# A change to a kernel

A Trainium2 kernel in raw Bass. Each change is traced through the code before it is run; then its result is given, and at the end why.

## The inputs

From the reference program:

~~~python
kernel_name = 'mk_conv_seq_d4_conv_nchw256_r4_002b4e'
~~~

The reference program's inputs, by name, type and shape:

~~~text
x: float32 [8, 64, 24, 24]
L0_conv_w_off: float32 [27, 64, 3, 3]
L0_conv_b_off: float32 [27]
L0_conv_w_dcn: float32 [64, 64, 3, 3]
L0_conv_b_dcn: float32 [64]
L0_conv_gamma: float32 [64]
L0_conv_beta: float32 [64]
L0_conv_running_mean: float32 [64]
L0_conv_running_var: float32 [64]
L1_conv_w_off: float32 [27, 64, 3, 3]
L1_conv_b_off: float32 [27]
L1_conv_w_conv: float32 [64, 64, 3, 3]
L1_conv_b_conv: float32 [64]
L1_conv_gamma: float32 [64]
L1_conv_beta: float32 [64]
L1_conv_run_mean: float32 [64]
L1_conv_run_var: float32 [64]
L2_conv_w1: float32 [64, 64, 3, 3]
L2_conv_w2: float32 [64, 64, 3, 3]
L2_conv_w_mask: float32 [1, 64, 1, 1]
L2_conv_b_mask: float32 [1]
L3_conv_w_q_right: float32 [1, 64]
L3_conv_w_v_right: float32 [32, 64]
L3_conv_w_up: float32 [64, 32]
L3_conv_b_up: float32 [64]
L3_conv_w_q_left: float32 [32, 64]
L3_conv_w_v_left: float32 [32, 64]
L3_conv_cr_wq: float32 [8, 64]
L3_conv_cr_bq: float32 [8]
L3_conv_cr_wk: float32 [8, 64]
L3_conv_cr_bk: float32 [8]
L3_conv_cr_wv: float32 [64, 64]
L3_conv_cr_bv: float32 [64]
L3_conv_gamma: float32 [1]
~~~

## The kernel

This version passes the check below. Parts that the changes do not touch are left out, as marked.

~~~python
import itertools
from contextlib import ExitStack
import numpy as np
from concourse import bass, mybir
ALU = mybir.AluOpType
ACT = mybir.ActivationFunctionType
AX = mybir.AxisListType.X
F32 = mybir.dt.float32
F16 = mybir.dt.float16
B, C, H, W = 8, 64, 24, 24
HW = H * W
PAIRS = B // 2
HP, WP = H + 2, W + 2
HALF = HW // 2
HR = H // 2
TAPS = 9
EPS = 1e-5
SIDE = 8
NT = H // SIDE
TILES = NT * NT
SCALE16 = 1024.0
REACH = (2, 1)
REACH_MARGIN = 0.01
GUARD = 8
G = 4
NG = H // G
GP = G * W
CQ = 8
# ... lines 29 to 38 left out
    first = max(0, cy * SIDE - REACH[l] - shift)
    last = min(H, cy * SIDE + SIDE + REACH[l] - shift)
# ... lines 41 to 52 left out
        self.sem = ctx.enter_context(nc.semaphore(name))
# ... lines 54 to 58 left out
class Ring:
# ... lines 60 to 65 left out
        for u, (item, _, _) in enumerate(items):
            total[u % n] += fills(item)
            self.place[item] = (u % n, total[u % n])
        self.before = {item: items[u - n][0] if u >= n else None for u, (item, _, _) in enumerate(items)}
        self.last = {u % n: item for u, (item, _, _) in enumerate(items)}
        assert len(self.place) == len(items)
        self.full = [Signal(nc, ctx, f"{name}{t}_full", total[t]) for t in range(n)]
    def tile(self, item):
        return self.tiles[self.place[item][0]]
# ... lines 75 to 80 left out
    def may_fill(self, i, item):
        if self.before[item] is None:
            return self.read[self.last[self.place[item][0]]][0](i, 0)
        return self.emptied(i, self.before[item])
# ... lines 85 to 97 left out
    for item in PREPARE:
# ... lines 99 to 101 left out
        elif item in kinds:
# ... lines 103 to 109 left out
def build(nc, a, out):
    ctx = ExitStack()
    with ctx:
        def sb(name, shape, dt=F32):
            return ctx.enter_context(nc.sbuf_tensor(name, shape, dt))
# ... lines 115 to 120 left out
        work_t = [ctx.enter_context(nc.psum_tensor(f"work{s}_ps", [128, 2, 512], F32)) for s in range(2)]
        att_t = [ctx.enter_context(nc.psum_tensor(f"att{s}_ps", [128, 512], F32)) for s in range(2)]
        ysum = ctx.enter_context(nc.psum_tensor("ysum", [128, 2, 512], F32))
        const = {n: sb(f"{n}_sb", list(v.shape), v.dtype) for n, v in a.items() if n != "x"}
        woff, boff, wdcn, bn = const["woff"], const["boff"], const["wdcn"], const["bn"]
        grid, unit, selp, sely, selx, part = (const[n] for n in ("grid", "unit", "selp", "sely", "selx", "part"))
        bnw = sb("bnw", [128, 2, 4])
        zero16 = sb("zero16", [128, 512], F16)
        xd = [sb(f"xd{n}", [128, 2, HW]) for n in range(2)]
        xpad = [sb(f"xpad{n}", [128, HP, WP]) for n in range(3)]
        hpad = sb("hpad", [128, HP, WP])
        mpad = sb("mpad", [128, HP, WP])
        coords = sb("coords", [96, HW])
        msk = sb("msk", [96, HW])
        off16 = sb("off16", [128, GUARD + HW + GUARD], F16)
        mask16 = sb("mask16", [128, GUARD + HW + GUARD], F16)
# ... lines 137 to 144 stand in the diff
        shared = sb("shared", [128, HP * W + 3 * HW])
        hmax = shared[:, 0:HP * W].rearrange("p (h w) -> p h w", w=W)
        dil, lgt, lgd = (shared[:, HP * W + n * HW:HP * W + (n + 1) * HW] for n in range(3))
        relu1 = dil
        c2 = lgd
        x3 = sb("x3", [128, HW])
        pl = [sb(f"pl{n}", [128, HW]) for n in range(2)]
        small = sb("small", [128, 24])
        reach = sb("reach", [64, 2, 32])
        wide = sb("wide", [1, 2], mybir.dt.int32)
        ublk = sb("ublk", [128, 128])
        xt = [sb(f"xt{n}", [128, HW]) for n in range(2)]
        xt.append(xt[0])
        xcol = x3[:]
        qs = sb("qs", [128, NG, GP])
        kraw = sb("kraw", [128, NG * W])
        ks = sb("ks", [128, NG, 4, W])
        vs = sb("vs", [GP, 2, NG, 128])
# ... lines 163 to 169 stand in the diff
        ow = pl
        mix = ow[0]
        ares = [xt[0], xt[1], sb("ares", [128, HW])]
        share = ares[2]
# ... lines 174 to 176 left out
        other_borders = ctx.enter_context(nc.semaphore("borders_set"))
# ... lines 178 to 180 left out
        x1_padded = sig("x1_padded", 4)
# ... lines 182 to 192 left out
        hatx_hi = sig("hatx_hi", 6)
# ... lines 194 to 198 left out
        wide_read = ctx.enter_context(nc.semaphore("wide_read"))
# ... lines 200 to 288 left out
        work = Ring(nc, ctx, "work", work_t, items, fills=lambda item: 4 if item[0] == "z" else 1)
# ... lines 290 to 301 left out
        att = Ring(nc, ctx, "att", att_t, items)
        n_first, n_const = len(FIRST), len(const) - len(FIRST)
        block = ctx.enter_context(nc.Block())
        NMX, SUM, RCP, XS, XR, CTX, SE, SA, SR, XM, XA, AVG, U, BUPN = 0, 2, 4, 6, 7, 8, 9, 10, 11, 12, 13, 14, 15, 16
# ... lines 306 to 317 left out
        def at(view, start, dims):
            return bass.AP(view.tensor, view.offset + start, [view.ap[0]] + [list(d) for d in dims])
        def y_summed(i, l):
            return prod_used(i, l * TAPS * 8)
        def half_rows(cy, l, ky):
            first, last = row_window(l, ky, cy)
# ... lines 324 to 337 left out
        def _(sp):
# ... lines 339 to 363 left out
        def z_copy(i, eng, copy, signal, l, t):
            item = ("z", l, t)
            eng.wait_ge(*work.filled(i, item))
            copy(zt[:, t, :].rearrange("p (j n) -> p j n", j=2),
                 work.tile(item)[:, :, 0:HALF]).then_inc(signal.sem, 1)
# ... lines 369 to 372 left out
        def n_x(l):
            return NT * H * width(l)
# ... lines 375 to 377 left out
        def _(pool):
            nc.gpsimd.memset(xpad[0][:], 0.0).then_inc(s_border, 1)
# ... lines 380 to 383 left out
            def convolve(i, between):
# ... lines 385 to 391 left out
                for l in range(2):
                    if l == 1:
                        pool.wait_ge(*x1_padded(i, 4))
                        for s in range(2):
                            copy(in_tiles(xd[1][s * C:(s + 1) * C, s, :]),
                                 by_tile(xpad[1][s * C:(s + 1) * C])).then_inc(xd1_ready.sem, 1)
                        pool.wait_ge(*xd1_ready(i, 2))
                    between(l * STEPS_PER_LAYER)
                    for kind, t in preparation(between, l, "ym"):
                        k = l * 3 + t
                        if kind == "y":
                            n, hat, hat16 = n_y(l, t), hatf_y[k % 2], haty[t]
                            pool.wait_ge(*haty_f(i, k + 1))
# ... lines 405 to 411 stand in the diff
            def attend(i, part, x=0):
                if part == "qkv":
                    pool.wait_ge(*xt_ready(i, max(2, x + 1)))
# ... lines 415 to 417 left out
                if part == "log":
# ... lines 419 to 423 left out
                    p_b = by_image(pr, 1).unsqueeze(2).broadcast_to([GP, 2 * NG, G, W])
                    k_b = const["blk"][:].unsqueeze(1).broadcast_to([GP, 2 * NG, G, W])
                    nc.gpsimd.tensor_tensor(pb[:, 1], p_b, k_b, ALU.mult).then_inc(pb_ready[1].sem, 1)
            run(pool, convolve, attend)
        @block.scalar
        def _(act):
# ... lines 430 to 436 stand in the diff
                for l in range(2):
                    act.wait_ge(*y_summed(i, l))
                    between(l * STEPS_PER_LAYER)
                    for kind, t in preparation(between, l, ("z", "y", "x", "exp", "mask")):
# ... lines 441 to 444 left out
                        if kind == "exp":
# ... lines 446 to 450 left out
                            nc.scalar.activation(msk[64:96, :], msk[64:96, :], ACT.Ln, bias=1.0).then_inc(mask_step.sem, 1)
# ... lines 452 to 454 left out
                        if kind == "y":
                            hat = hatf_y[k % 2]
                            n = n_y(l, t)
                            act.wait_ge(*work.filled(i, ("y", l, t)))
# ... lines 459 to 465 stand in the diff
                                                 scale=-SCALE16).then_inc(haty_f.sem, 1)
                        if kind == "x":
                            hat = hatf_x[k % 2]
                            n = n_x(l)
                            act.wait_ge(*work.filled(i, ("x", l, t)))
                            act.wait_ge(*hatx_done(i, max(0, k - 1)))
                            nc.scalar.activation(two(hat, n), work.tile(("x", l, t))[0:96, :, 0:n // 2],
# ... lines 473 to 476 left out
                    for k in range(TAPS):
                        item = ("hx", l, k)
                        n = n_x(l)
                        act.wait_ge(*work.filled(i, item))
                        act.wait_ge(*prod_ready(i, (l * TAPS + max(0, k - 2)) * NT))
                        nc.scalar.copy(hx[k % 3][:, 0:n].rearrange("p (x h n) -> p h x n", x=NT, h=2),
                                       work.tile(item)[:, :, 0:n // 2].rearrange("p h (x n) -> p h x n", x=NT)).then_inc(hx_ready.sem, 1)
                        between(step_tap(l, k))
                    act.wait_ge(*y_summed(i, l + 1))
                    for j in range(2):
                        for s in range(2):
# ... lines 488 to 490 left out
                            nc.scalar.activation(dst, grid3(ysum[j * C:(j + 1) * C, s, 0:HALF]), ACT.Relu,
                                                 bias=bnw[own, l, 3:4], scale=bnw[own, l, 2:3]).then_inc((x1_padded, y_read)[l].sem, 1)
            def softmax_exp(i, n, name):
                for h in range(2):
                    item = (name, h)
                    act.wait_ge(*att.filled(i, item))
                    nc.scalar.copy(pl[n][:, h * HALF:(h + 1) * HALF], att.tile(item)[:, 0:HALF]).then_inc(pl_ready[n].sem, 1)
# ... lines 498 to 500 left out
            def attend(i, part, x=0):
# ... lines 502 to 505 left out
                if part == "scale":
                    act.wait_ge(*att.filled(i, ("scale",)))
                    nc.scalar.activation(small[:, SE:SE + 1], att.tile(("scale",))[:, 0:1], ACT.Exp,
                                         bias=small[:, BUPN:BUPN + 1], scale=-1.0).then_inc(sc_exp.sem, 1)
# ... lines 510 to 512 left out
                    nc.scalar.activation(pl[1][:], pl[1][:], ACT.Ln, bias=1.0).then_inc(pp_step.sem, 1)
                    act.wait_ge(*pp_step(i, 2))
                    nc.scalar.activation(pl[1][:], pl[1][:], ACT.Exp, scale=-1.0).then_inc(pp_gate.sem, 1)
                if part == "qkv":
                    act.wait_ge(*att.filled(i, ("k", x)))
                    nc.scalar.activation(kraw[:], att.tile(("k", x))[:, 0:NG * W],
                                         ACT.Identity, bias=const["bk"][:, 0:1]).then_inc(k_raw.sem, 1)
                    for d in range(2):
                        for h in range(2):
                            item = ("v", x, d, h)
                            act.wait_ge(*att.filled(i, item))
                            nc.scalar.copy(vs[:, d, 3 * h:3 * h + 3, :],
                                           att.tile(item)[0:GP, 0:384].rearrange("p (g c) -> p g c", g=3)).then_inc(v_ready.sem, 1)
# ... lines 526 to 531 left out
                if part == "gap":
# ... lines 533 to 539 left out
                    nc.scalar.activation(share[:], share[:], ACT.Ln, bias=1.0).then_inc(g_step.sem, 1)
                if part == "turn":
                    for j in range(3):
                        item = ("p", x, 1, j)
                        act.wait_ge(*att.filled(i, item))
                        nc.scalar.copy(pt[:, 1, 4 * j:4 * j + 4, :],
                                       att.tile(item)[0:GP, 0:384].rearrange("p (g c) -> p g c", g=4)).then_inc(pt_ready[1].sem, 1)
                if part == "out":
                    act.wait_ge(*g_log(i, x + 1))
                    nc.scalar.activation(share[:], share[:], ACT.Exp).then_inc(g_ready.sem, 1)
                    for d in range(2):
                        for h in range(2):
# ... lines 552 to 558 left out
                            nc.scalar.activation(dst, src, ACT.Identity, bias=const["bv"][:, 0:1]).then_inc(o_ready.sem, 1)
            run(act, convolve, attend)
        @block.vector
        def _(dve):
# ... lines 563 to 569 stand in the diff
            v.tensor_scalar(bnw[:, :, 0], bn[:, :, 4], EPS, None, ALU.add).then_inc(s_bn, 1)
            dve.wait_ge(s_bn, 2)
            v.reciprocal(bnw[:, :, 0], bnw[:, :, 1]).then_inc(s_bn, 1)
            dve.wait_ge(s_bn, 3)
            v.tensor_tensor(bnw[:, :, 2], bnw[:, :, 0], bn[:, :, 1], ALU.mult).then_inc(s_bn, 1)
            dve.wait_ge(s_bn, 4)
            v.tensor_tensor(bnw[:, :, 1], bn[:, :, 0], bn[:, :, 3], ALU.subtract).then_inc(s_bn, 1)
            dve.wait_ge(s_bn, 5)
            v.tensor_tensor(bnw[:, :, 1], bnw[:, :, 1], bnw[:, :, 2], ALU.mult).then_inc(s_bn, 1)
            dve.wait_ge(s_bn, 6)
            v.tensor_tensor(bnw[:, :, 3], bnw[:, :, 1], bn[:, :, 2], ALU.add).then_inc(s_bn, 1)
# ... lines 581 to 587 stand in the diff
                ky, kx = divmod(k, 3)
                r0, r1 = row_window(l, ky, cy)
                n = width(l)
                bank, first = spread_at(l, ky, cy)
                out_view = prod[k % 2][cy][:, 0:NT * (r1 - r0) * n].rearrange("p (x r n) -> p x r n", x=NT, n=n)
                return v.tensor_tensor(out_view,
                                       at(work.tile(("hy", l, k))[:, bank, :], first + column(l, kx, 0)[0],
                                          [(SIDE, NT), (W, r1 - r0), (1, n)]),
# ... lines 596 to 611 left out
            def convolve_wide(i, l):
# ... lines 613 to 615 left out
                runs = dve.snap(wide_runs)
                batch = 0
                for h in range(2):
                    for k, c in itertools.product(range(3), range(NT)):
# ... lines 620 to 631 stand in the diff
                        if cy == 0:
                            for cx in range(NT):
                                v.tensor_copy(hx[0][:, cx * HALF:(cx + 1) * HALF], work_t[cx // 2][:, cx % 2, 0:HALF])
                            v.drain()
                        for cx in range(NT):
                            last = v.tensor_tensor(prod[0][cx][:, 0:HALF], work_t[1][:, 1, 0:HALF],
                                                   hx[0][:, cx * HALF:(cx + 1) * HALF], ALU.mult)
                        last.then_inc(wide_read, 1)
            def convolve(i, between):
                for l in range(2):
                    if l == 1:
                        w(x1_padded(i, 4))
                        for s in range(2):
                            v.tensor_copy(in_tiles(xd[1][(1 - s) * C:(2 - s) * C, s, :]),
                                          by_tile(xpad[1][s * C:(s + 1) * C])).then_inc(xd1_moved.sem, 1)
# ... lines 647 to 656 left out
                    v.tensor_copy(off16[0:64, GUARD:GUARD + HW], coords[0:64, :]).then_inc(offs_hi.sem, 1)
# ... lines 658 to 663 left out
                    for kind, t in preparation(between, l, ("z", "m", "log", "mask", "reach")):
# ... lines 665 to 682 left out
                        if kind == "mask":
                            w(mask_ready(i, l + 1))
                            v.tensor_scalar(mask16[64:96, GUARD:GUARD + HW], coords[64:96, :], MASK_SCALE, None,
                                            ALU.mult).then_inc(mask_hi.sem, 1)
                            w(mask_hi(i, l + 1))
                            v.scalar_tensor_tensor(out=mask16[96:128, GUARD:GUARD + HW], in0=coords[64:96, :], scalar=MASK_SCALE,
                                                   in1=mask16[64:96, GUARD:GUARD + HW],
                                                   op0=ALU.mult, op1=ALU.subtract).then_inc(mask_lo.sem, 1)
                        if kind == "m":
                            n = n_x(l)
                            k = l * 3 + t
                            item = ("m", l, t)
                            hat = hatf_x[k % 2]
                            w(work.filled(i, item))
                            w(hatx_f(i, k + 1))
# ... lines 698 to 704 stand in the diff
                    names = [f"dve_{name}_{nc.next_id()}" for name in ("wide", "narrow", "joined")]
                    is_wide = dve.value_load(wide[0:1, l:l + 1], min_val=0, max_val=1)
                    dve.br_cond(is_wide == 0, names[1], names[0]).branch_hint(hint)
# ... lines 708 to 727 left out
                v.tensor_tensor(rows(xpad[2], 0, H), rows(xpad[1], 0, H), grid3(relu1), ALU.add).then_inc(x2_ready.sem, 1)
                w(work.filled(i, ("gate",)))
                v.tensor_scalar(halves(lgt), work.tile(("gate",))[:, :, 0:HALF], const["bm"][:, 0:1], None,
                                ALU.add).then_inc(lgt_ready.sem, 1)
# ... lines 732 to 745 left out
                for h in range(2):
                    w(work.filled(i, ("conv1",)) if h else first_half(i, 3))
                    v.scalar_tensor_tensor(out=rows(hpad, h * HR, (h + 1) * HR),
                                           in0=grid3(work.tile(("conv1",))[:, h, 0:HALF]), scalar=0.0,
                                           in1=grid3(dil[:, h * HALF:(h + 1) * HALF]),
                                           op0=ALU.max, op1=ALU.mult).then_inc(h_ready.sem, 1)
                w(gate_ready(i, 1))
                for h in range(2):
                    w(work.filled(i, ("conv2",)) if h else first_half(i, 4))
                    v.scalar_tensor_tensor(out=grid3(c2[:, h * HALF:(h + 1) * HALF]),
                                           in0=grid3(work.tile(("conv2",))[:, h, 0:HALF]), scalar=0.0,
                                           in1=rows(mpad, h * HR, (h + 1) * HR),
                                           op0=ALU.max, op1=ALU.mult).then_inc(c2_relu.sem, 1)
                w(c2_relu(i, 2))
                v.tensor_tensor(grid3(c2), grid3(c2), rows(mpad, 0, H), ALU.mult).then_inc(c2_gated.sem, 1)
# ... lines 761 to 770 left out
            def attend(i, part, x=0):
# ... lines 772 to 779 left out
                    v.tensor_scalar(ublk[:], const["oneb"][:], small[:, U:U + 1], None, ALU.mult).then_inc(ublk_ready.sem, 1)
                if part == "pixel":
# ... lines 782 to 787 left out
                    v.tensor_tensor(small[:, XR:XR + 1], small[:, XS:XS + 1], small[:, RCP:RCP + 1],
                                    ALU.mult).then_inc(xs_ready.sem, 1)
                    softmax_max(i, 1)
                if part == "ctx":
# ... lines 792 to 796 left out
                    v.tensor_scalar(pl[1][:], pl[1][:], small[:, RCP + 1:RCP + 2], None, ALU.mult).then_inc(pp_ready.sem, 1)
                if part == "scale":
# ... lines 799 to 803 left out
                    v.tensor_scalar(xt[0][:], x3[:], small[:, SR:SR + 1], None, ALU.mult).then_inc(xt_ready.sem, 1)
                    w(pp_gate(i, 1))
                    v.tensor_tensor(xt[1][:], x3[:], pl[1][:], ALU.mult).then_inc(xt_ready.sem, 1)
                if part == "qkv":
# ... lines 808 to 815 left out
                    v.tensor_tensor(ks[:], kraw[:].rearrange("p (g v) -> p g v", g=NG).unsqueeze(2).broadcast_to([128, NG, 4, W]),
                                    const["kblk"][:].unsqueeze(1).broadcast_to([128, NG, 4, W]),
                                    ALU.mult).then_inc(k_ready.sem, 1)
                flat = es[:].rearrange("p g b v -> p (g b) v")
                probs = pr[:].rearrange("p g b v -> p (g b) v")
                if part == "energy":
                    for h in range(2):
                        item = ("e", x, h)
                        w(att.filled(i, item))
                        v.tensor_tensor(es[:, 3 * h:3 * h + 3].rearrange("p g b v -> p g (b v)"),
                                        att.tile(item)[0:GP, 0:HALF].rearrange("p (g n) -> p g n", g=3),
                                        const["emask"][:].unsqueeze(1).broadcast_to([GP, 3, 4 * W]), ALU.add).then_inc(e_ready.sem, 1)
# ... lines 828 to 837 left out
                if part == "log":
# ... lines 839 to 841 left out
                    v.tensor_tensor(probs, probs, st[:, 4, :].unsqueeze(2).broadcast_to([GP, 4 * NG, W]),
                                    ALU.mult).then_inc(p_norm.sem, 1)
                    w(p_norm(i, x + 1))
                    v.tensor_tensor(pb[:, 0], by_image(pr, 0).unsqueeze(2).broadcast_to([GP, 2 * NG, G, W]),
                                    const["blk"][:].unsqueeze(1).broadcast_to([GP, 2 * NG, G, W]),
# ... lines 847 to 853 stand in the diff
                        item = ("d", x, h)
                        w(att.filled(i, item))
                        v.tensor_copy(gap[:, h * HALF:(h + 1) * HALF], att.tile(item)[:, 0:HALF]).then_inc(d_ready.sem, 1)
                if part == "turn":
                    for j in range(3):
                        item = ("p", x, 0, j)
                        w(att.filled(i, item))
                        v.tensor_copy(pt[:, 0, 4 * j:4 * j + 4, :],
                                      att.tile(item)[0:GP, 0:384].rearrange("p (g c) -> p g c", g=4)).then_inc(pt_ready[0].sem, 1)
# ... lines 863 to 865 left out
                if part == "mix":
# ... lines 867 to 870 left out
                    v.tensor_tensor(mix[:], mix[:], share[:], ALU.mult).then_inc(m_mul.sem, 1)
# ... lines 872 to 874 left out
                    v.scalar_tensor_tensor(out=ares[x][:], in0=mix[:], scalar=const["gamma"][:, 0:1], in1=xt[x][:],
                                           op0=ALU.mult, op1=ALU.add).then_inc(a_ready.sem, 1)
# ... lines 877 to 879 left out
            run(dve, convolve, attend)
        @block.tensor
        def _(pe):
# ... lines 883 to 891 stand in the diff
            pe.reg_mov(wide_runs, 0)
            def conv(i, item, weights, src, m, inputs):
                w(work.may_fill(i, item))
                for h in range(2):
                    w(inputs[h])
                    for k in range(TAPS):
                        r = k // 3 + h * HR
                        last = mm(work.tile(item)[0:m, h, 0:HALF], weights[:, k, :],
                                  src[:, r:r + HR, k % 3:k % 3 + W], start=(k == 0), stop=(k == TAPS - 1))
                    if h == 0:
                        last.then_inc(first_half.sem, 1)
                last.then_inc(work.full_sem(item), 1)
            def spread_x(i, l, k):
# ... lines 905 to 909 left out
                for h in range(2):
                    last = mm(work.tile(item)[:, h, 0:n], selx[:, ky, :], hatx[kx][:, h * n:(h + 1) * n], start=True, stop=True)
                last.then_inc(work.full_sem(item), 1)
            def spread_y(i, l, k, cys):
# ... lines 914 to 919 left out
                for cy in cys:
                    r0, r1 = row_window(l, ky, cy)
                    n = (r1 - r0) * W
                    first = sum(e - f for f, e in row_windows(l, ky)[:cy]) * W
                    bank, c0 = spread_at(l, ky, cy)
                    last = mm(work.tile(item)[:, bank, c0:c0 + n], sely[:, kx, :], haty[ky][:, first:first + n],
                              start=True, stop=True, skip_group_check=True)
                last.then_inc(work.full_sem(item) if 1 in cys else hy_first.sem, 1)
            def add_up(l, k, cys):
# ... lines 929 to 933 left out
                for cx in range(NT):
                    c0, ca, cb = column(l, kx, cx)
                    for cy, j, a0, a1 in jobs:
                        r0, r1 = row_window(l, ky, cy)
                        for s in range(2):
                            own = slice(s * C, (s + 1) * C)
                            last = mm(at(ysum[j * C:(j + 1) * C, s, :], (a0 - j * HR) * W + ca, [(W, a1 - a0), (1, cb - ca)]),
                                      zt[own, NT * cy + cx, k * C:(k + 1) * C],
                                      at(prod[k % 2][cy][own, :], (cx * (r1 - r0) + a0 - r0) * n + ca - c0,
                                         [(n, a1 - a0), (1, cb - ca)]),
# ... lines 944 to 949 stand in the diff
                w(hx_ready(i, (l + 1) * TAPS))
                def coordinates(tile, select, src, first, h):
                    return mm(tile, select, src[first:128, GUARD + h * HALF:GUARD + (h + 1) * HALF], start=True, stop=True)
                for h in range(2):
                    for k, c in itertools.product(range(3), range(NT)):
                        if batch:
                            w((wide_read, runs * WIDE_BATCHES + batch))
                        coordinates(work_t[0][0:96, 0, 0:HALF], selp[:, 3 * k + c, :], off16, 0, h).then_inc(wide_full, 1)
                        batch += 1
                    for k, c in itertools.product(range(3), range(NT)):
                        w((wide_read, runs * WIDE_BATCHES + batch))
                        coordinates(work_t[0][0:96, 0, 0:HALF], selp[:, 9 + 3 * k + c, :], off16, 0, h)
                        coordinates(work_t[0][0:96, 1, 0:HALF], selp[64:128, 18 + k, :], mask16, 64, h).then_inc(wide_full, 1)
                        batch += 1
                    for k, cy in itertools.product(range(TAPS), range(NT)):
# ... lines 965 to 974 left out
                        pe.nop(nofuse=True)
                        for cx in range(NT):
                            for s in range(2):
                                own = slice(s * C, (s + 1) * C)
                                last = mm(ysum[h * C:(h + 1) * C, s, 0:HALF], zt[own, NT * cy + cx, k * C:(k + 1) * C],
                                          prod[0][cx][own, 0:HALF], start=False, stop=True, skip_group_check=True)
                                if h == 1 and k == TAPS - 1 and cy == NT - 1 and cx == NT - 1:
                                    last.then_inc(prod_used.sem, TAPS * 4)
# ... lines 983 to 988 stand in the diff
                        w((loaded, 16 * n_const))
                    between(l * STEPS_PER_LAYER)
                    hint = pe.mark_branch_hint_location()
                    for kind, t in preparation(between, l, "zyxm"):
                        item = (kind, l, t)
                        tile = work.tile(item)
                        if kind == "z":
                            if t == 0:
                                if l == 0:
                                    w(x_loaded(i, 64))
                                else:
                                    w(xd1_ready(i, 2))
                                    w(xd1_moved(i, 2))
                            w(work.may_fill(i, item))
                            pe.nop(nofuse=True)
                            for s in range(2):
                                for j in range(2):
                                    own = slice(j * C, (j + 1) * C)
# ... lines 1007 to 1012 stand in the diff
                            w(coords_ready(i, l + 1))
                            first, half = 0, n_y(l, t) // 2
                            for cy, (r0, r1) in enumerate(row_windows(l, t)):
                                end = first + (r1 - r0) * W
                                for b in range(2):
# ... lines 1018 to 1024 stand in the diff
                            w(coords_ready(i, l + 1))
# ... lines 1026 to 1041 stand in the diff
                        w(x1_padded(i, 4))
# ... lines 1043 to 1048 stand in the diff
                    w(reach_flag(i, l + 1))
                    pe.nop(nofuse=True)
                    names = [f"pe_{name}_{nc.next_id()}" for name in ("wide", "narrow", "joined")]
                    is_wide = pe.value_load(wide[0:1, l:l + 1], min_val=0, max_val=1)
                    pe.br_cond(is_wide == 0, names[1], names[0]).branch_hint(hint)
                    with nc.body(names[0], valid_engines=[pe.engine]):
                        for k in range(TAPS):
                            pe.sem_inc(hy_first.sem, 1)
                            pe.sem_inc(work.full_sem(("hy", l, k)), 1)
# ... lines 1058 to 1063 left out
                    with nc.body(names[1], valid_engines=[pe.engine]):
                        spread_y(i, l, 0, (0, 2))
                        spread_y(i, l, 0, (1,))
                        for k in range(TAPS):
# ... lines 1068 to 1072 left out
                            if k + 1 < TAPS:
                                spread_y(i, l, k + 1, (1,))
                            w(prod_ready(i, (l * TAPS + k) * NT + 3))
                            add_up(l, k, (1,))
# ... lines 1077 to 1082 stand in the diff
                    last = mm(work.tile(("gate",))[:, h, 0:HALF], const["wm"][:],
                              xpad[2][:, 1 + h * HR:1 + (h + 1) * HR, 1:W + 1], start=True, stop=True)
                last.then_inc(work.full_sem(("gate",)), 1)
                conv(i, ("conv1",), const["w1"], xpad[2], 128, [x2_ready(i, 1)] * 2)
                conv(i, ("conv2",), const["w2"], hpad, 128, [h_ready(i, 2)] * 2)
            def one(i, item, lhsT, rhs, m):
                w(att.may_fill(i, item))
                mm(att.tile(item)[0:m, 0:rhs.shape[-1]], lhsT, rhs, start=True, stop=True).then_inc(att.full_sem(item), 1)
            def attend(i, part, x=0):
# ... lines 1092 to 1110 left out
                if part == "qkv":
# ... lines 1112 to 1115 left out
                    for h in range(2):
                        item = ("q", x, h)
                        w(att.may_fill(i, item))
                        for r in range(G):
                            for d in range(2):
                                dst = att.tile(item)[64 * d:64 * d + 64, 0:HALF].rearrange("p (g r n) -> p g r n", g=3, r=G)
                                last = mm(dst[:, :, r, :], const["wq"][:, r, :], views[d][:, 3 * h:3 * h + 3, r, :],
                                          start=True, stop=True, skip_group_check=True)
                        last.then_inc(att.full_sem(item), 1)
                    item = ("k", x)
                    w(att.may_fill(i, item))
                    for r in range(G):
                        for d in range(2):
                            last = mm(att.tile(item)[64 * d:64 * d + 64, 0:NG * W].rearrange("p (g n) -> p g n", g=NG),
                                      const["wk"][:, r, :], views[d][:, :, r, :], start=(r == 0), stop=(r == G - 1),
                                      skip_group_check=True)
                    last.then_inc(att.full_sem(item), 1)
                    w(xcol_ready(i, x + 1))
                    for d, h in dh:
                        item = ("v", x, d, h)
                        w(att.may_fill(i, item))
                        for g in range(3):
                            last = mm(att.tile(item)[0:GP, g * 128:(g + 1) * 128], (src, xcol)[d][:, (3 * h + g) * GP:(3 * h + g + 1) * GP], const["wv"][:],
                                      start=True, stop=True, skip_group_check=True)
                        last.then_inc(att.full_sem(item), 1)
                if part == "energy":
                    w(q_ready(i, 2 * x + 2))
                    w(k_ready(i, x + 1))
                    for h in range(2):
                        item = ("e", x, h)
                        w(att.may_fill(i, item))
                        for g in range(3):
                            last = mm(att.tile(item)[0:GP, g * 4 * W:(g + 1) * 4 * W], qs[:, 3 * h + g, :],
# ... lines 1149 to 1155 left out
                if part == "gap":
                    w(lset_ready(i, x + 1))
                    for h in range(2):
# ... lines 1159 to 1163 left out
                        last = mm(sums, const["pick"][:, 1, :],
                                  lset[:].rearrange("p g (r n) -> p n g r", r=G)[:, h * HR:(h + 1) * HR],
                                  start=False, stop=True)
                        last.then_inc(att.full_sem(item), 1)
                if part == "turn":
                    for s in range(2):
                        w(pb_ready[s](i, x + 1))
                        for j in range(3):
                            item = ("p", x, s, j)
                            w(att.may_fill(i, item))
                            for q in range(4):
                                last = nc.tensor.transpose(att.tile(item)[0:GP, q * GP:(q + 1) * GP],
                                                           pb[:, s, 4 * j + q].rearrange("p r v -> p (r v)"), const["ident"][:])
                            last.then_inc(att.full_sem(item), 1)
                if part == "out":
# ... lines 1179 to 1181 left out
                    for d, h in dh:
                        item = ("o", x, d, h)
                        w(att.may_fill(i, item))
                        for g in range(3):
                            for s in range(2):
                                j = 3 * h + g
                                last = mm(att.tile(item)[s * C:(s + 1) * C, g * GP:(g + 1) * GP],
                                          vs[:, d, j, s * C:(s + 1) * C], pt[:, s, 2 * j + d, :],
                                          start=True, stop=True, skip_group_check=True)
                        last.then_inc(att.full_sem(item), 1)
# ... lines 1192 to 1203 left out
        for block, part in enumerate((t[..., 0:18:2], t[..., 1:18:2], t[..., 18:27])):
            out[s, :, :, 32 * block + 9 * s:32 * block + 9 * s + 9] = part
    return out.reshape(2 * C, TAPS, 96)
def offset_bias(b):
    out = np.zeros(96, np.float32)
    for s in range(2):
        for block, part in enumerate((b[0:18:2], b[1:18:2], b[18:27])):
            out[32 * block + 9 * s:32 * block + 9 * s + 9] = part
    return out
def group_weights(w):
    out = np.zeros((2, C, G, 2, G, CQ), np.float32)
    for s in range(2):
# ... lines 1216 to 1228 stand in the diff
            for c in range(NT):
                for kind, shift, index, u in ((0, ky, 3 * ky + c, kx), (1, kx, 9 + 3 * kx + c, ky)):
                    own = selp[:, index, u, :, s]
# ... lines 1232 to 1234 left out
                    own[one] = 2.0 * (shift - 1 - SIDE * c - np.arange(SIDE))
            selp[64 + 9 * s + k, 18 + kx, ky, :, s] = 1.0 / MASK_SCALE
            selp[96 + 9 * s + k, 18 + kx, ky, :, s] = 1.0 / MASK_SCALE
    sely = np.zeros((3, 2, 2, SIDE, 3, 2, SIDE, SIDE), np.float16)
    selx = np.zeros((3, 2, 2, SIDE, 3, 2, SIDE, SIDE), np.float16)
# ... lines 1240 to 1242 left out
    part = np.zeros((3, 2, 2 * SIDE, 3), np.float32)
# ... lines 1244 to 1253 left out
    pick = np.zeros((NG, 2, 2, 2, 2, C), np.float32)
    kblk = np.zeros((2, 2, G * CQ, 2, 2, W), np.float32)
    for s in range(2):
        for d in range(2):
            pick[:, d, s, d, s, :] = 1 - 2 * d
            kblk[d, s, :, d, s, :] = 1.0
    gblk = np.repeat(np.eye(NG, dtype=np.float32), 4, axis=0)
    oneb = np.zeros((2, C, 2, C), np.float32)
    for s in range(2):
# ... lines 1263 to 1272 stand in the diff
    from concourse.bass_utils import run_bass_kernel_spmd
    p = {n: np.asarray(v) for n, v in inputs.items()}
    def norm(l, names):
        return np.stack([np.concatenate([p[f"L{l}_conv_{n}"]] * 2) for n in names], axis=1)
    def spread(v):
        return diagonal(np.broadcast_to(v.reshape(C, 1), (C, C)), C, C)
    bq = np.zeros((2, G, CQ, G, W), np.float32)
# ... lines 1280 to 1283 left out
    arrays = {
# ... lines 1285 to 1297 left out
        "bq": np.tile(bq.reshape(2 * G * CQ, GP), (2, 1)), "bk": np.tile(p["L3_conv_cr_bk"], 4 * G)[:, None],
# ... lines 1299 to 1309 left out
~~~

## The check

Each version is built for the chip and then run in the instruction-level simulator with its race detector on. The run must end, and the outputs must be finite and agree with the reference within bounds. A version can fail by a data race, a semaphore race, a deadlock, NaN or inf, wrong values, a read of memory that it has not written, or a refusal by the build. The simulator fills memory that was never written with NaN and refuses most reads of bytes that still belong to an earlier tile.

## Change 1, to the kernel above

~~~diff
--- before.py
+++ after.py
@@ -137,8 +137,8 @@
         y_most = x_most = NT * H * width(0)
         hatf_y = [sb(f"hatf_y{n}", [96, y_most]) for n in range(2)]
         hatf_x = [sb(f"hatf_x{n}", [96, x_most]) for n in range(2)]
-        haty = [sb(f"haty{n}", [96, y_most], F16) for n in range(3)]
-        hatx = [sb(f"hatx{n}", [96, x_most], F16) for n in range(3)]
+        haty = [sb(f"haty{n}", [128, y_most], F16) for n in range(3)]
+        hatx = [sb(f"hatx{n}", [128, x_most], F16) for n in range(3)]
         hx = [sb(f"hx{n}", [128, x_most]) for n in range(3)]
         zt = sb("zt", [128, TILES, TAPS * C])
         prod = [[sb(f"prod{n}{cy}", [128, NT * width(0) * width(0)]) for cy in range(NT)] for n in range(2)]
@@ -163,7 +163,7 @@
         es = sb("es", [GP, NG, 4, W])
         pr = sb("pr", [GP, NG, 4, W])
         st = sb("st", [GP, 5, 4 * NG])
-        lset = sb("lset", [4 * NG, NG, GP])
+        lset = sb("lset", [128, NG, GP])
         pb = sb("pb", [GP, 2, 2 * NG, G, W])
         pt = shared[0:GP, 0:4 * NG * GP].rearrange("p (s j n) -> p s j n", s=2, j=2 * NG)
         gap = sb("gap", [128, HW])
@@ -405,7 +405,7 @@
                         else:
                             n, hat, hat16 = n_x(l), hatf_x[k % 2], hatx[t]
                             pool.wait_ge(*hatx_hi(i, k + 1))
-                        nc.gpsimd.tensor_tensor(hat16[:, 0:n], hat[:, 0:n], hat16[:, 0:n],
+                        nc.gpsimd.tensor_tensor(hat16[0:96, 0:n], hat[:, 0:n], hat16[0:96, 0:n],
                                                 ALU.subtract).then_inc((haty_done if kind == "y" else hatx_done).sem, 1)
                     for k in range(TAPS):
                         between(step_tap(l, k))
@@ -430,7 +430,7 @@
             act.wait_ge(s_bn, 1)
             nc.scalar.activation(bnw[:, :, 1], bnw[:, :, 0], ACT.Sqrt).then_inc(s_bn, 1)
             act.wait_ge(s_bn, 8)
-            act.wait_ge(other_borders, 7)
+            act.wait_ge(other_borders, 14)
             nc.scalar.preload_act_table_set("natural_log_exp_and_others")
             act.wait_ge(loaded, 16 * n_const)
             def convolve(i, between):
@@ -459,7 +459,7 @@
                             act.wait_ge(*haty_done(i, max(0, k - 1)))
                             nc.scalar.activation(two(hat, n), y_view(work.tile(("y", l, t)), l, t), ACT.Abs).then_inc(dist_y.sem, 1)
                             act.wait_ge(*dist_y(i, k + 1))
-                            nc.scalar.activation(haty[t][:, 0:n], hat[:, 0:n], ACT.Relu, bias=part[:, 2:3],
+                            nc.scalar.activation(haty[t][0:96, 0:n], hat[:, 0:n], ACT.Relu, bias=part[:, 2:3],
                                                  scale=part[:, 1:2]).then_inc(haty_hi.sem, 1)
                             act.wait_ge(*haty_hi(i, k + 1))
                             nc.scalar.activation(hat[:, 0:n], hat[:, 0:n], ACT.Relu, bias=unit[:, 0:1],
@@ -563,7 +563,7 @@
             def w(pair):
                 dve.wait_ge(*pair)
             v = nc.vector
-            for buf in (xpad[1], xpad[2], hpad, zero16, off16, mask16):
+            for buf in (xpad[1], xpad[2], hpad, zero16, off16, mask16, *haty, *hatx, lset):
                 v.memset(buf[:], 0.0).then_inc(other_borders, 1)
             v.memset(mpad[:], MASKED).then_inc(other_borders, 1)
             dve.wait_ge(first_loaded, 16 * n_first)
@@ -581,7 +581,7 @@
             v.tensor_scalar(small[:, BUPN:BUPN + 1], const["bup"][:], -1.0, None, ALU.mult).then_inc(s_bn, 1)
             v.memset(reach[:], 0.0).then_inc(s_bn, 1)
             dve.wait_ge(s_bn, 9)
-            dve.wait_ge(other_borders, 7)
+            dve.wait_ge(other_borders, 14)
             wide_runs = dve.alloc_register("wide_runs_dve")
             dve.reg_mov(wide_runs, 0)
             def multiply(i, l, k, cy):
@@ -620,12 +620,12 @@
                         batch += 1
                         w((wide_full, runs * WIDE_BATCHES + batch))
                         wide_hat(work_t[0][0:96, 0, 0:HALF], hatf_y[0][:, 0:HALF],
-                                 haty[k][:, c * HALF:(c + 1) * HALF]).then_inc(wide_read, 1)
+                                 haty[k][0:96, c * HALF:(c + 1) * HALF]).then_inc(wide_read, 1)
                     for k, c in itertools.product(range(3), range(NT)):
                         batch += 1
                         w((wide_full, runs * WIDE_BATCHES + batch))
                         wide_hat(work_t[0][0:96, 0, 0:HALF], hatf_x[0][:, 0:HALF],
-                                 hatx[k][:, c * HALF:(c + 1) * HALF], work_t[0][0:96, 1, 0:HALF]).then_inc(wide_read, 1)
+                                 hatx[k][0:96, c * HALF:(c + 1) * HALF], work_t[0][0:96, 1, 0:HALF]).then_inc(wide_read, 1)
                     for k, cy in itertools.product(range(TAPS), range(NT)):
                         batch += 1
                         w((wide_full, runs * WIDE_BATCHES + batch))
@@ -698,7 +698,7 @@
                             v.tensor_tensor(two(hat, n), work.tile(item)[0:96, :, 0:n // 2], two(hat, n),
                                             ALU.mult).then_inc(hatx_m.sem, 1)
                             w(hatx_m(i, k + 1))
-                            v.tensor_scalar(hatx[t][:, 0:n], hat[:, 0:n], part[:, 0:1], None, ALU.mult).then_inc(hatx_hi.sem, 1)
+                            v.tensor_scalar(hatx[t][0:96, 0:n], hat[:, 0:n], part[:, 0:1], None, ALU.mult).then_inc(hatx_hi.sem, 1)
                     w((loaded, 16 * n_const))
                     w(reach_flag(i, l + 1))
                     dve.nop(nofuse=True)
@@ -847,7 +847,7 @@
                                     ALU.mult).then_inc(pb_ready[0].sem, 1)
                 if part == "lse":
                     w(att.filled(i, ("lse", x)))
-                    v.tensor_tensor(lset[:], att.tile(("lse", x))[0:4 * NG, 0:GP].unsqueeze(1).broadcast_to([4 * NG, NG, GP]),
+                    v.tensor_tensor(lset[0:4 * NG], att.tile(("lse", x))[0:4 * NG, 0:GP].unsqueeze(1).broadcast_to([4 * NG, NG, GP]),
                                     const["gblk"][:].unsqueeze(2).broadcast_to([4 * NG, NG, GP]), ALU.mult).then_inc(lset_ready.sem, 1)
                 if part == "gap":
                     for h in range(2):
@@ -883,9 +883,9 @@
             mm = nc.tensor.matmul
             def w(pair):
                 pe.wait_ge(*pair)
-            w((other_borders, 7))
+            w((other_borders, 14))
             w((first_loaded, 16 * n_first))
-            for tile in work_t:
+            for tile in work_t + [ysum]:
                 for b in range(2):
                     mm(tile[:, b, :], zero16[:, 0:128], zero16[:], start=True, stop=True)
             wide_runs = pe.alloc_register("wide_runs_pe")
@@ -944,6 +944,11 @@
                                       start=False, stop=True, skip_group_check=True)
                             if cx == NT - 1:
                                 last.then_inc(prod_used.sem, 1)
+            def select(first, n):
+                return at(selp[first:128, n, :], 0, [(1, 128)])
+            def keep_busy(n):
+                for _ in range(n):
+                    mm(ysum[:, 1, HALF:512], zero16[:, 0:128], zero16[:, HALF:512], start=False, stop=True, skip_group_check=True)
             def convolve_wide(i, l):
                 runs = pe.snap(wide_runs)
                 batch = 0
@@ -983,6 +988,8 @@
                 assert batch == WIDE_BATCHES
             def convolve(i, between):
                 for l in range(2):
+                    if l == 1:
+                        keep_busy(10)
                     conv(i, ("offsets", l), woff[:, l], xpad[l], 96,
                          [x_padded(i, 2)] * 2 if l == 0 else [x1_padded(i, 4)] * 2)
                     if l == 0:
@@ -1007,6 +1014,7 @@
                                     pixels = xd[l][own, s, t * SIDE * SIDE:(t + 1) * SIDE * SIDE]
                                     mm(tile[s * C:(s + 1) * C, j, 0:HALF], pixels, wdcn[own, l, j * HALF:(j + 1) * HALF],
                                        start=True, stop=True).then_inc(work.full_sem(item), 1)
+                            keep_busy(2)
                             continue
                         w(work.may_fill(i, item))
                         if kind == "y":
@@ -1018,7 +1026,7 @@
                                     f, e = max(first, b * half), min(end, (b + 1) * half)
                                     if f < e:
                                         p0 = GUARD + r0 * W + f - first
-                                        last = mm(tile[0:96, b, f - b * half:e - b * half], selp[:, 3 * t + cy, :],
+                                        last = mm(tile[:, b, f - b * half:e - b * half], select(0, 3 * t + cy),
                                                   off16[:, p0:p0 + e - f], start=True, stop=True, skip_group_check=True)
                                 first = end
                         if kind == "x":
@@ -1026,16 +1034,17 @@
                             n = HR * width(l)
                             for h in range(2):
                                 for cx in range(NT):
-                                    last = mm(tile[0:96, h, cx * n:(cx + 1) * n], selp[:, 9 + 3 * t + cx, :],
+                                    last = mm(tile[:, h, cx * n:(cx + 1) * n], select(0, 9 + 3 * t + cx),
                                               at(off16[:], GUARD + h * HALF + column(l, t, cx)[0], [(W, HR), (1, width(l))]),
                                               start=True, stop=True, skip_group_check=True)
                         if kind == "m":
                             w(mask_lo(i, l + 1))
                             for h in range(2):
-                                last = mm(tile[0:96, h, 0:n_x(l) // 2], selp[64:128, 18 + t, :],
+                                last = mm(tile[:, h, 0:n_x(l) // 2], select(64, 18 + t),
                                           at(mask16[64:128, :], GUARD + h * HALF + column(l, t, 0)[0],
                                              [(SIDE, NT), (W, HR), (1, width(l))]), start=True, stop=True)
                         last.then_inc(work.full_sem(item), 1)
+                        keep_busy(2)
                     if l == 0:
                         w(y_read(i, 0))
                     else:
@@ -1043,6 +1052,7 @@
                     for s in range(2):
                         mm(ysum[:, s, 0:HALF], zero16[:, 0:128], zero16[:, 0:HALF], start=True, stop=True)
                     spread_x(i, l, 0)
+                    keep_busy(8)
                     w(haty_done(i, l * 3 + 3))
                     w(z_act(i, (l + 1) * len(Z_ACT)))
                     w(z_dve(i, (l + 1) * len(Z_DVE)))
@@ -1077,6 +1087,7 @@
                             between(step_tap(l, k))
                         pe.br(names[2])
                     nc.switch_bb(names[2])
+                keep_busy(10)
                 w(x2_ready(i, 1))
                 w(work.may_fill(i, ("gate",)))
                 for h in range(2):
@@ -1216,13 +1227,15 @@
         for r in range(G):
             out[s, :, r, s, r, :] = w.T
     return out.reshape(2 * C, G, 2 * G * CQ)
+def rows128(v):
+    return np.concatenate([v, np.zeros((128 - v.shape[0],) + v.shape[1:], v.dtype)])
 def shape_constants():
     one, number = 32 + 2 * TAPS, {0: 33 + 2 * TAPS, 1: 34 + 2 * TAPS}
     grid = np.zeros((96, H, W), np.float32)
     grid[one] = 0.5
     grid[number[0]] = np.arange(H)[:, None] / GRID_SCALE
     grid[number[1]] = np.arange(W)[None, :] / GRID_SCALE
-    selp = np.zeros((128, 21, 3, 2, 2, SIDE), np.float16)
+    selp = np.zeros((128, 22, 3, 2, 2, SIDE), np.float16)
     for k in range(TAPS):
         ky, kx = divmod(k, 3)
         for s in range(2):
@@ -1263,10 +1276,10 @@
         oneb[s, :, s, :] = 1.0
     return {
         "grid": grid.reshape(96, HW), "bounds": bounds, "unit": np.full((96, 1), SCALE16, np.float32),
-        "selp": selp.reshape(128, 21, 96), "sely": sely.reshape(96, 3, 128), "selx": selx.reshape(96, 3, 128),
+        "selp": selp.reshape(128, 22, 96), "sely": rows128(sely.reshape(96, 3, 128)), "selx": rows128(selx.reshape(96, 3, 128)),
         "part": part.reshape(96, 3),
         "emask": emask.reshape(GP, 4 * W), "blk": blk.reshape(GP, G, W), "ident": np.eye(GP, dtype=np.float32),
-        "pick": pick.reshape(4 * NG, 2, 128), "kblk": kblk.reshape(128, 4, W), "gblk": gblk, "oneb": oneb.reshape(128, 128),
+        "pick": rows128(pick.reshape(4 * NG, 2, 128)), "kblk": kblk.reshape(128, 4, W), "gblk": gblk, "oneb": oneb.reshape(128, 128),
     }
 def kernel(**inputs):
     import concourse.bacc as bacc
~~~

### Trace

1. The diff, hunk by hunk.
- `haty`, `hatx` grow from 96 to 128 partitions, and `lset` from 24 to 128.
- The Pool, ACT and DVE writers of these tiles are narrowed to `[0:96]` or `[0:4 * NG]`.
- Seven more DVE memsets increment `other_borders`; the ACT, DVE and PE waits go from 7 to 14.
- The PE's opening zero matmuls now also cover both banks of `ysum`.
- `select` builds a 128-column stationary view of `selp`.
- `keep_busy(n)` issues n matmuls into `ysum[:, 1, HALF:512]`, `start=False`, with no wait and no increment.
- It is called at the head of layer 1, after each z, y, x and m item, after `spread_x(i, l, 0)`, and before `w(x2_ready(i, 1))`.
- The y, x and m matmuls write 128 partitions instead of 96.
- `selp` gets a 22nd slab; `sely`, `selx` and `pick` are padded to 128 rows.

2. Does `other_borders` reach 14? The tuple holds 6 + 3 + 3 + 1 = 13 buffers, and `mpad` adds one: 14. Before the change it was 6 + 1 = 7, which matches the old constant. All three printed waits ask for the full count, so no partial sum can satisfy them.

3. Shapes of the contractions. `mm(..., selx[:, ky, :], hatx[kx][:, h * n:(h + 1) * n])` now contracts over 128 rows on both sides, and `sely` with `haty` does the same. `pick[:, 1, :]` meets `lset[:]`, both 128 rows. Rows 96..127 of the hats and rows 24..127 of `lset` are written by the new memsets, which the PE awaits in `w((other_borders, 14))`. The narrowed writers never touch them, and the padded weights there are zero. The sums are unchanged. The first matmul of the "gap" group, lines 1159 to 1163, is left out.

4. Does `select` stay inside `selp`? A row holds 22 × 96 = 2112 elements. The largest index is 18 + 2 = 20, which reads elements 1920..2047. The extra 32 columns come from the next slab and feed only output partitions 96..127. The printed readers take `[0:96]` of the work tile; `y_view` is left out. `select(64, 18 + t)` starts at partition 64, as does `mask16[64:128, :]`. The access is in bounds and legal.

5. Space. Widening a tile in partitions adds no bytes per partition. `selp` grows by 96 × 2 = 192 bytes. No PSUM tensor is added.

6. Are the bytes that `keep_busy` accumulates onto written? `for tile in work_t + [ysum]` writes `tile[:, b, :]`, all 512 columns, with `start=True`. Columns 288..511 of bank 1 then hold zero. Later, `mm(ysum[:, s, 0:HALF], ..., start=True)` clears the bits of the whole bank and sets them for columns 0..287. The next dummy matmul overwrites columns 288..511 with zero. With `start=False` it clears no bit of the real sums. The values stay finite and `add_up` accumulates as before.

7. Who else touches bank 1 of `ysum`? `ysum` is `[128, 2, 512]` fp32, so `ysum[:, 1, :]` is one 2 KiB bank. ACT reads it after each layer:
`act.wait_ge(*y_summed(i, l + 1))`, then for `j`, `s` in 0..1, `grid3(ysum[j * C:(j + 1) * C, s, 0:HALF])`, incrementing `(x1_padded, y_read)[l]`.
The reads with s = 1 lie in bank 1: partitions 0..63 for j = 0 and 64..127 for j = 1. `keep_busy` writes all 128 partitions of that bank, so it shares every quadrant with them. The columns are disjoint: 0..287 read, 288..511 written. The Trainium skill, "PSUM — Partial Sum Buffer", states that two engines on one bank × quadrant collide even at disjoint columns, and that the guard must go by bank, not by address.

8. The call at the head of layer 1, first trip. Layer 0 ends when the last `add_up` matmul brings `prod_used` to the value `y_summed(0, 1)`. That increment releases ACT's four reads. The PE goes on through `between(step_tap(l, k))`, `pe.br(names[2])` and `nc.switch_bb(names[2])`, then to
`if l == 1: keep_busy(10)`.
Only after it comes `conv(i, ("offsets", l), ..., [x1_padded(i, 4)] * 2)`, whose `w(inputs[h])` is the first printed PE wait that shows ACT's reads have finished. The ten dummy writes therefore sit between the increment that frees the reads and the wait that closes them. The purpose of the call is to fill exactly that idle gap. The body of `between` is left out. In ACT's code, `between(step_tap(l, k))` precedes the `ysum` reads, so a wait there on ACT's attention work for the same step does not cover them. No printed line orders the PE write against the ACT read in bank 1.

9. The call after both layers. The last `add_up` of layer 1 brings `prod_used` to the value `y_summed(i, 2)`, and ACT begins the four reads that increment `y_read`. The PE runs `keep_busy(10)` and only then `w(x2_ready(i, 1))`. The wait that follows from those reads again comes after the dummy writes. This is a second unordered pair in the same bank.

10. The `keep_busy(2)` calls in the preparation.
- l = 1: they follow `conv`, which waited for `x1_padded(i, 4)`. All four layer-0 reads are complete, and the layer-1 reads need `prod_used` increments from later matmuls, which complete in program order on the PE.
- l = 0, i = 0: no read of `ysum` has taken place, and these calls are safe.
- l = 0, i ≥ 1: `w(y_read(i, 0))` comes after them, but the previous trip's `w(x2_ready(i, 1))` precedes them. `x2_ready` follows the DVE's read of `relu1`; its waits, lines 708 to 727, are left out.

11. `keep_busy(8)` follows `w(y_read(i, 0))` for l = 0 or `w(x1_padded(i, 4))` for l = 1, and the zeroing matmuls. Earlier reads are closed by those waits, and later reads wait for `y_summed`.

12. Neighbours and counts. The dummy matmuls carry no increment. `last.then_inc(work.full_sem(item), 1)` still sits on the real matmul, and the four z increments still match `fills`. No semaphore total other than `other_borders` changes, so no new cycle of waits arises. Pool's subtract on `hat16[0:96, 0:n]` follows `haty_f` or `hatx_hi`, whose producers passed the wait for 14, which orders it after the memsets.

13. Weighing. Counts, shapes, bounds and values close in steps 2 to 6 and 12. Steps 8 and 9 leave TensorE writes and ScalarE reads in bank 1 of `ysum` with no semaphore between them. That gap is in the program on every schedule, and the one at the head of layer 1 is met on the first trip. The bytes are disjoint, so the outputs in simulation would be right, and the failure rests on the bank rule. The forecast is a data race in the form of a PSUM bank conflict, first at `keep_busy(10)` before the layer-1 offset convolution.

Verdict before the run: it fails with a data race (chance of passing: 14 in 100).

### Result

The version failed with a data race.

~~~text
PsumBankConflict: PSUM bank conflict (core 0): Activation READ(ysum) and the earlier PE WRITE(ysum) both use PSUM bank 7, partitions 0-31, and nothing orders them: the earlier instruction is PE instruction #413 and engine Activation is only synchronized with PE instructions through #403.
Prior Instruction I-7869 :  PE Matmult out=[dt.float32@ysum_set+800:[[1024, 128], [1, 224]]] in=[dt.float16@zero16_set+288:[[512, 128], [1, 224]], dt.float16@zero16_set:[[512, 128], [1, 128]]] start_tensor_calc=False stop_tensor_calc=True tile_size=(128, 128) tile_position=(0, 0) 
Current Instruction I-411 : ACT Activation out=[dt.float32@xpad1_set+43291:[[676, 64], [26, 12], [1, 24]]] in=[dt.float32@ysum_set+512:[[1024, 64], [1, 288]], dt.float32@bnw_set+515:[[8, 64], [1, 1]], dt.float32@bnw_set+514:[[8, 64], [1, 1]], 0] func=ActivationFunctionType.Relu  update:S[x1_padded]++1
~~~

## Trying a fix

Steps 7 and 8 found it. PE instruction #413 writes `ysum` at +800, which is bank 1 from column 288; the Activation I-411 reads it at +512, the s = 1 slice, in PSUM bank 7. Step 9's second call has the same slip. A repair needs a target bank without concurrent readers.

~~~diff
--- before.py
+++ after.py
@@ -947,7 +947,7 @@
             def select(first, n):
                 return at(selp[first:128, n, :], 0, [(1, 128)])
-            def keep_busy(n):
+            def keep_busy(n, tile=ysum):
                 for _ in range(n):
-                    mm(ysum[:, 1, HALF:512], zero16[:, 0:128], zero16[:, HALF:512], start=False, stop=True, skip_group_check=True)
+                    mm(tile[:, 1, HALF:512], zero16[:, 0:128], zero16[:, HALF:512], start=False, stop=True, skip_group_check=True)
             def convolve_wide(i, l):
                 runs = pe.snap(wide_runs)
@@ -990,5 +990,6 @@
                 for l in range(2):
                     if l == 1:
-                        keep_busy(10)
+                        w(work.may_fill(i, ("offsets", l)))
+                        keep_busy(10, work.tile(("offsets", l)))
                     conv(i, ("offsets", l), woff[:, l], xpad[l], 96,
                          [x_padded(i, 2)] * 2 if l == 0 else [x1_padded(i, 4)] * 2)
@@ -1088,7 +1089,7 @@
                         pe.br(names[2])
                     nc.switch_bb(names[2])
-                keep_busy(10)
+                w(work.may_fill(i, ("gate",)))
+                keep_busy(10, work.tile(("gate",)))
                 w(x2_ready(i, 1))
-                w(work.may_fill(i, ("gate",)))
                 for h in range(2):
                     last = mm(work.tile(("gate",))[:, h, 0:HALF], const["wm"][:],
~~~

Both groups of ten now write the work tile that the PE fills next, after its `may_fill` wait and still before `x1_padded` or `x2_ready`, so the gap stays filled and `ysum` is left to ACT. The real matmuls begin with `start=True`, and no count or space total changes. The risks are the left-out body of `emptied`, above all after a wide branch, and the left-out waits behind `x2_ready` that guard the small calls on later trips. A pass is likely. Chance of passing: 83 in 100.

The patched version passed the check.

The pass confirms both groups of ten in the work tiles; neither group's move was tested alone, and the patched version was not run on a chip. The body of `emptied` is left out, so the printed lines alone do not show that `may_fill` orders the new writes after every earlier reader of the work tile, above all after a wide branch; for the paths that ran, the patch rests on the check. The patch cures the reported fault: neither group of ten writes `ysum` any more, so none of those dummy writes can meet ACT's reads of it. For the two groups of ten it gives up any dummy work before `may_fill`. "A repair needs a target bank without concurrent readers" is too narrow: waiting for `x1_padded(i, 4)` or `y_read` before the calls would also order the pair, without filling the gap.

## Why change 1 failed

The rule is in the message and in the Trainium skill, "PSUM — Partial Sum Buffer": two engines on one bank × quadrant must be ordered, even at disjoint columns. That page says an overlap on the chip raises `PSUM_COLLISION` and corrupts reads, so a chip would be harmed too wherever the two accesses overlap in time. Before the change, `w(y_read(i, 0))` or `w(x1_padded(i, 4))` came before the PE wrote `ysum` again.

The trace in hindsight. Steps 7 and 8 decided it. Step 8 rested on the left-out body of `between`; the message shows the pair unordered, which settles that doubt. Step 9's second pair was never reached (not run), and the patched version does not have it. Steps 3 and 4 left the first "gap" matmul and `y_view` open; the patched version keeps those hunks as they were and passed, so neither fails the check. It also keeps the calls of step 10, whose case i ≥ 1 rested on left-out DVE waits, and no conflict was reported there. Step 13's claim of right outputs for the failing version was not run to the end.

To carry over. When filler matmuls are added to keep the PE busy, find the PSUM bank and quadrants they write and check that a semaphore orders them against every other engine's access to that bank, since unused columns of a live bank are not free. Look first at calls placed between the increment that releases a reader and the wait for that reader's completion.
